# A change to a kernel

A Trainium2 kernel in Tile. Each change is traced through the code before it is run; then its result is given, and at the end why.

## The inputs

From the reference program:

~~~python
kernel_name = 'mk_conv_seq_d2_conv_nhwc96_6575f0'
~~~

The reference program's inputs, by name, type and shape:

~~~text
x: float32 [4, 128, 96, 96]
L0_conv_g_w: float32 [64, 128]
L0_conv_g_b: float32 [64]
L0_conv_theta_w: float32 [64, 128]
L0_conv_theta_b: float32 [64]
L0_conv_phi_w: float32 [64, 128]
L0_conv_phi_b: float32 [64]
L0_conv_W_w: float32 [128, 64]
L0_conv_W_b: float32 [128]
L0_conv_bn_gamma: float32 [128]
L0_conv_bn_beta: float32 [128]
L0_conv_bn_mean: float32 [128]
L0_conv_bn_var: float32 [128]
L1_conv_g_w: float32 [64, 128]
L1_conv_g_b: float32 [64]
L1_conv_theta_w: float32 [64, 128]
L1_conv_theta_b: float32 [64]
L1_conv_phi_w: float32 [64, 128]
L1_conv_phi_b: float32 [64]
L1_conv_W_w: float32 [128, 64]
L1_conv_W_b: float32 [128]
L1_conv_bn_gamma: float32 [128]
L1_conv_bn_beta: float32 [128]
L1_conv_bn_mean: float32 [128]
L1_conv_bn_var: float32 [128]
~~~

## The kernel

This version passes the check below. Parts that the changes do not touch are left out, as marked.

~~~python
from contextlib import ExitStack
import concourse.bass as bass
import concourse.tile as tile
from concourse import mybir
from concourse.bass import ts
from concourse.masks import make_identity
from concourse._compat import with_exitstack
F32 = mybir.dt.float32
I32 = mybir.dt.int32
AF = mybir.ActivationFunctionType
ALU = mybir.AluOpType
AX = mybir.AxisListType
PSUM = bass.MemoryType.PSUM
P = 128
B, C, CI, H, W = 4, 128, 64, 96, 96
HW = H * W
NK = (H // 2) * (W // 2)
QT = 512
NQ = HW // QT
KT = 128
NKT = NK // KT
GT = 6
CC = 4 * W
MC = 384
NMC = NK // MC
BN_EPS = 1e-5
PARAMS = ["g_w", "g_b", "theta_w", "theta_b", "phi_w", "phi_b", "W_w", "W_b",
          "bn_gamma", "bn_beta", "bn_mean", "bn_var"]
PT = 2 * QT
NP = HW // PT
KB = 2
NB = NKT // KB
FIRST = 6
KEYS = (15, 17, 31)
THETAS = 5
TURNS, HALVES, INVERT = (8, 4), (12, 2), (13, 6)
NORM, PROJECT = (1, 10), (3, 12)
SQ = 32
EXPS = 7
WARM = (5, 3)
CYCLE = 2 * NB
ORDER = ((0, 0), (1, 0), (0, 1), (2, 0), (1, 1), (3, 0), (2, 1), (3, 1))
SHIFT = 35.0
SUM_MIN, SUM_MAX = 1e-20, 1e30
@with_exitstack
def shifted_blocks(ctx: ExitStack, tc: tile.TileContext, x: bass.AP, layers, out: bass.AP, flag):
    nc = tc.nc
    const = ctx.enter_context(tc.tile_pool(name="const", bufs=1))
    prep = ctx.enter_context(tc.tile_pool(name="prep", bufs=1))
    xp = ctx.enter_context(tc.tile_pool(name="xp", bufs=3))
    kvp = ctx.enter_context(tc.tile_pool(name="kvp", bufs=2))
    work = ctx.enter_context(tc.tile_pool(name="work", bufs=2))
    ps_sc = ctx.enter_context(tc.tile_pool(name="ps_sc", bufs=2, space=PSUM))
    ps_av = ctx.enter_context(tc.tile_pool(name="ps_av", bufs=1, space=PSUM))
    ps_misc = ctx.enter_context(tc.tile_pool(name="ps_misc", bufs=2, space=PSUM))
# ... lines 56 to 58 left out
    ident = const.tile([P, P], F32, name="ident")
    make_identity(nc, ident)
    eps = const.tile([P, 1], F32, name="eps")
    nc.vector.memset(eps, BN_EPS)
    nshift = const.tile([P, 1], F32, name="nshift")
    nc.vector.memset(nshift, -SHIFT)
    ones = const.tile([P, CI], F32, name="ones")
    nc.vector.memset(ones, 1.0)
    notes = const.tile([P, len(ORDER) * NP + 1, 2], F32, name="notes")
    nc.vector.memset(notes, 0.0)
    limits = const.tile([P, 2], F32, name="limits")
    for i, limit in enumerate((SUM_MAX, 1.0 / SUM_MIN)):
        nc.vector.memset(limits[:, i : i + 1], limit)
    def load_x(b, n=6):
        xt = xp.tile([C, HW], F32, tag="x", name=f"x_{b}")
        src = x[b].rearrange("c h w -> c (h w)")
        for i in range(n):
            nc.sync.dma_start(out=xt[:, ts(i, HW // n)], in_=src[:, ts(i, HW // n)])
        return xt
    def as_row(src):
        return src.rearrange("(o c) -> o c", o=1)
    def transposed(src, rows, cols, name, ps=None):
        if ps is None:
            ps = ps_misc.tile([P, QT], F32, tag="misc", name=f"{name}_ps")
        nc.tensor.transpose(ps[:cols, :rows], src, ident[:rows, :rows])
        t = const.tile([cols, rows], F32, name=name)
        nc.vector.tensor_copy(t, ps[:cols, :rows])
        return t
    def turned(dst, src):
        squares = [(i, j) for i in range(src.shape[0] // SQ) for j in range(src.shape[1] // SQ)]
        def step(some):
            for i, j in some:
                nc.vector.transpose(dst[ts(j, SQ), ts(i, SQ)], src[ts(i, SQ), ts(j, SQ)])
        return [lambda n=n: step(squares[n : n + 4]) for n in range(0, len(squares), 4)]
    class Layer:
        def __init__(self, l, p):
            self.l, self.p, self.col = l, p, {}
        def load_gphi(self, engines):
            self.gphi_nat = prep.tile([2 * CI, C], F32, name=f"gphi_nat_{self.l}")
            for i, key in enumerate(("g", "phi")):
                engines[i].dma_start(out=self.gphi_nat[ts(i, CI), :], in_=self.p[f"{key}_w"])
        def load_theta(self, engine):
            self.theta_nat = prep.tile([CI, C], F32, name=f"theta_nat_{self.l}")
            engine.dma_start(out=self.theta_nat, in_=self.p["theta_w"])
        def load_W(self, engine):
            self.W_nat = prep.tile([C, CI], F32, name=f"W_nat_{self.l}")
            engine.dma_start(out=self.W_nat, in_=self.p["W_w"])
            self.g_b = prep.tile([C, CI], F32, name=f"g_b_{self.l}")
            engine.dma_start(out=self.g_b, in_=self.p["g_b"].partition_broadcast(C))
        def make_std(self):
            self.std = prep.tile([C, 1], F32, name=f"std_{self.l}")
            nc.scalar.activation(self.std, self.col["bn_var"], AF.Sqrt, bias=eps)
        def make_gphi(self):
            self.gphi = transposed(self.gphi_nat, 2 * CI, C, f"gphiT_{self.l}")
        def make_theta(self, ps=None):
            self.theta = transposed(self.theta_nat, CI, C, f"thetaT_{self.l}", ps=ps)
        def make_scale(self):
            nc.vector.reciprocal(self.inv, self.std)
            nc.vector.tensor_mul(self.inv, self.inv, self.col["bn_gamma"])
            nc.vector.tensor_scalar(self.W_bn, self.W_nat, self.inv, None, ALU.mult)
        def steps_gphi(self):
            self.gphi = const.tile([C, 2 * CI], F32, name=f"gphiT_{self.l}")
            return turned(self.gphi, self.gphi_nat)
        def steps_theta(self):
            self.theta = const.tile([C, CI], F32, name=f"thetaT_{self.l}")
            return turned(self.theta, self.theta_nat)
        def steps_W(self):
            self.W = const.tile([2 * CI, C], F32, name=f"WT_{self.l}")
            self.W_bn = prep.tile([C, CI], F32, name=f"W_bn_{self.l}")
            self.inv = prep.tile([C, 1], F32, name=f"inv_{self.l}")
            twice = lambda: nc.scalar.copy(self.W[CI:, :], self.W[:CI, :])
            return [self.make_scale] + turned(self.W[:CI, :], self.W_bn) + [twice, self.make_shift]
        def make_shift(self):
            nc.vector.tensor_mul(self.g_b, self.g_b, self.W_bn)
            through = prep.tile([C, 1], F32, name=f"through_{self.l}")
            nc.vector.tensor_reduce(through, self.g_b, AX.X, ALU.add)
            shift = const.tile([C, 1], F32, name=f"shift_{self.l}")
            nc.vector.tensor_sub(shift, self.col["W_b"], self.col["bn_mean"])
            nc.vector.scalar_tensor_tensor(
                shift, shift, self.inv, self.col["bn_beta"], op0=ALU.mult, op1=ALU.add
            )
            nc.vector.tensor_add(shift, shift, through)
            self.shift = shift
    def columns(wanted, name, engine):
        rows = prep.tile([SQ, C], F32, name=f"rows_{name}")
# ... lines 144 to 148 left out
        def make(ps=None):
            if ps is None:
                cols = const.tile([C, SQ], F32, name=f"cols_{name}")
                for step in turned(cols, rows):
                    step()
            else:
                cols = transposed(rows[: len(wanted), :], len(wanted), C, f"cols_{name}", ps=ps)
            for i, (w, key) in enumerate(wanted):
                w.col[key] = cols[:, i : i + 1]
        return make
    def two_banks(name):
        return [ps_misc.tile([P, QT], F32, tag="misc", name=f"{name}_{i}") for i in range(2)]
    def crosswise(part, take):
        def half(step):
            for c in range(2):
                for i in range(2):
                    out, lhsT, rhs = part(i, ts(i ^ step, CI), c)
                    nc.tensor.matmul(out, lhsT=lhsT, rhs=rhs, start=step == 0, stop=step == 1)
        return (lambda: half(0)), (lambda: half(1)), take
    class Block:
        def __init__(self, xt, w, store, name):
            self.xt, self.w, self.store, self.name = xt, w, store, name
        def begin_keys(self):
            name = self.name
            self.gphi = kvp.tile([P, NK], F32, tag="gphi", name=f"gphi_{name}", bufs=1)
            self.phi = kvp.tile([P, NK], F32, tag="phi", name=f"phi_{name}")
            self.gT = kvp.tile([P, NKT, CI], F32, tag="gT", name=f"gT_{name}")
            self.centre = kvp.tile([P, 1], F32, tag="centre", name=f"centre_{name}")
        def chunk(self, k, rows):
            first, height, left, width = ((0, 8, 0, 64), (8, 8, 0, 64), (0, 16, 64, 32))[k % 3]
            first += k // 3 * 16
            pixels = self.xt[rows, :].rearrange("p (h w) -> p h w", w=W)
            return pixels[:, first : first + height, left : left + width]
        def pool(self, k, ps):
            w = self.chunk(k, slice(0, CI)).shape[2] // 2
            nc.vector.tensor_reduce(
                self.gphi[:, ts(k, KT)].rearrange("p (h w) -> p h w", w=w),
                ps.rearrange("p (h a w b) -> p h w a b", a=2, b=2, w=w),
                AX.XY,
                ALU.max,
            )
        def products(self, k, ps, upper=True, lower=True):
            pixels = self.chunk(k, slice(0, P))
            n = pixels.shape[1] // 2
            some = slice(0 if upper else n, 2 * n if lower else n)
            cols = slice(0 if upper else QT // 2, QT if lower else QT // 2)
            for c in range(2):
                nc.tensor.matmul(
                    ps[ts(c, CI), cols], lhsT=self.w.gphi[:, ts(c, CI)],
                    rhs=pixels[:, some, :], start=True, stop=True,
                )
        def banks(self, j):
            if j % 2 == 0:
                return two_banks(f"gphi_ps_{self.name}_{j}")
            ps = ps_sc.tile([P, PT], F32, tag="sc", name=f"gphi_ps_{self.name}_{j}")
            return [ps[:, ts(i, QT)] for i in range(2)]
        def pooled(self, j):
            pss = self.banks(j)
            for step in (self.products, self.pool):
                for i in range(2):
                    step(j * KB + i, pss[i])
        def pooled_first(self, between):
            pss = self.banks(0) + self.banks(1)
            self.products(0, pss[0])
            self.products(2, pss[2], lower=False)
            between()
            self.pool(0, pss[0])
            self.products(1, pss[1])
            self.pool(1, pss[1])
            self.products(2, pss[2], upper=False)
            self.products(3, pss[3])
            return pss[2:]
        def chunks(self, j):
            pss = two_banks(f"gphi_ps_{self.name}_{j}")
            def part(i, rows, c):
                return (
                    pss[i][ts(c, CI), :], self.w.gphi[rows, ts(c, CI)],
                    self.chunk(j * KB + i, rows),
                )
            def take():
                for i in range(2):
                    self.pool(j * KB + i, pss[i])
            return crosswise(part, take)
        def centring(self, n):
            centre, gphi = self.centre, self.gphi
            nc.vector.tensor_reduce(centre[CI:, :], gphi[CI:, : n * KT], AX.X, ALU.add)
            nc.vector.tensor_scalar(
                centre[CI:, :], centre[CI:, :], -1.0 / (n * KT), None, ALU.mult
            )
        def centred(self, keys):
            nc.scalar.activation(
                self.phi[CI:, keys], self.gphi[CI:, keys], AF.Identity, bias=self.centre[CI:, :]
            )
        def copied(self, keys):
            nc.scalar.copy(self.phi[:CI, keys], self.phi[CI:, keys])
        def batch(self, j):
            self.centred(ts(j, KB * KT))
            self.copied(ts(j, KB * KT))
        def square(self, i, k):
            tiles = ts(i, GT)
            g = self.gphi[:CI, :].rearrange("p (t k) -> p t k", k=KT)
            for c in range(CI // 32):
                nc.vector.transpose(
                    self.gT[ts(k, 32), tiles, ts(c, 32)], g[ts(c, 32), tiles, ts(k, 32)]
                )
    class Pair:
        def __init__(self, blk, p, number):
            self.blk, self.p, self.number = blk, p, number
            self.name = f"{blk.name}_{p}"
            self.es = {}
            self.last = number == len(ORDER) * NP - 1
        def theta(self, ps):
            for h in range(2):
                nc.tensor.matmul(
                    ps[ts(h, CI), :], lhsT=self.blk.w.theta,
                    rhs=self.blk.xt[:, ts(2 * self.p + h, QT)], start=True, stop=True,
                )
        def theta_alone(self):
            pss = two_banks(f"theta_ps_{self.name}")
            def make():
                for c in range(2):
                    for r in range(2):
                        nc.tensor.matmul(
                            pss[r][ts(c, CI), :], lhsT=self.blk.w.theta[ts(r, CI), :],
                            rhs=self.blk.xt[ts(r, CI), ts(2 * self.p + c, QT)],
                            start=True, stop=True,
                        )
            def take():
                self.take_theta(pss[0])
                nc.vector.tensor_add(self.th, self.th, pss[1])
            return make, take
        def take_theta(self, ps):
            self.th = work.tile([P, QT], F32, tag="theta", name=f"theta_{self.name}", bufs=3)
            nc.scalar.activation(self.th, ps, AF.Identity, bias=self.blk.w.col["theta_b"])
        def scores(self, k):
            ps = ps_sc.tile([P, PT], F32, tag="sc", name=f"sc_{self.name}_{k}")
            for c in range(2):
                for h in range(2):
                    nc.tensor.matmul(
                        ps[ts(c, CI), ts(h, QT)],
                        lhsT=self.blk.phi[ts(h, CI), ts(2 * k + c, CI)],
                        rhs=self.th[ts(h, CI), :], start=True, stop=True,
                    )
            e = work.tile([P, PT], F32, tag="exp", name=f"exp_{self.name}_{k}", bufs=EXPS)
            nc.scalar.activation(e, ps, AF.Exp, bias=nshift)
            self.es[k] = e
        def add_up(self, k):
            e = self.es[k]
            if k == 1:
                self.sum = work.tile([P, PT], F32, tag="sum", name=f"sum_{self.name}")
                nc.vector.tensor_add(self.sum, self.es[0], e)
            elif k > 1 and not (self.last and k == NKT - 1):
                nc.vector.tensor_add(self.sum, self.sum, e)
        def values(self, k):
            if k == 0:
                self.av = ps_av.tile([P, PT], F32, tag="av", name=f"av_{self.name}")
# ... lines 305 to 312 left out
            if k == NKT - 1 and not self.last:
                self.halves = work.tile([P, PT], F32, tag="halves", name=f"halves_{self.name}")
                nc.scalar.copy(self.halves, self.av)
        def last_denominators(self):
            n = QT // 2
            self.rc, dens = self.sum[:, :QT], []
            for i in range(2):
                den = ps_sc.tile([P, PT], F32, tag="sc", name=f"den_last_ps_{i}")[:, :n]
                for part in (self.sum, self.es[NKT - 1]):
                    for h in range(2):
                        nc.tensor.matmul(
                            den[ts(h, CI), :], lhsT=ones,
                            rhs=part[:, h * QT + i * n : h * QT + (i + 1) * n],
                            start=part is self.sum, stop=part is not self.sum,
                        )
                dens.append(den)
            for i in (0, 1):
                for k in range(n // P):
                    nc.vector.reciprocal(
                        self.rc[:, ts(i * n // P + k, P)], dens[i][:, ts(k, P)]
                    )
                if i == 0:
                    self.sum_up(dens[1], 0, 1)
            self.sum_up(dens[0], 0, 0)
            for i in range(2):
                self.sum_up(self.rc[:, ts(i, n)], 1, i)
        def sum_up(self, src, what, i):
            n = self.number + i
            nc.scalar.activation(
                self.th[:, : src.shape[1]], src, AF.Identity, accum_out=notes[:, n, what : what + 1]
            )
        def turn(self, h):
            if h == 0:
                self.turned = work.tile(
                    [P, QT], F32, tag="turned", name=f"turned_{self.name}"
                )
                self.parts = work.tile(
                    [P, SQ], F32, tag="parts", name=f"parts_{self.name}", bufs=1
                )
            nc.vector.transpose(self.turned, self.sum[:, ts(h, QT)])
            nc.vector.tensor_reduce(
                self.parts[:, ts(h, QT // SQ)],
                self.turned.rearrange("p (b k) -> p b k", k=SQ), AX.X, ALU.add,
            )
        def invert(self):
            four = work.tile(
                [SQ, P // SQ, SQ], F32, tag="four", name=f"four_{self.name}", bufs=1
            )
            both = work.tile([SQ, 2, SQ], F32, tag="both", name=f"both_{self.name}", bufs=1)
# ... lines 362 to 369 left out
            n = QT // SQ
            for h in range(2):
                row = self.turned[h * CI : h * CI + 1, :]
                nc.sync.dma_start(
                    out=row.rearrange("o (b k) -> o b k", k=SQ), in_=both[ts(h, n), 1, :]
                )
            for h in range(2):
                row = self.turned[h * CI : h * CI + 1, :]
                nc.sync.dma_start(
                    out=self.rc[ts(h, CI), :],
                    in_=row.unsqueeze(1).to_broadcast([1, CI, QT]),
                )
        def add_halves(self):
            self.y = self.halves[:, :QT]
            nc.vector.tensor_add(self.y, self.y, self.halves[:, QT:])
        def normalise(self):
            nc.vector.tensor_mul(self.y, self.y, self.rc)
        def multiply(self):
            self.pss = two_banks(f"W_ps_{self.name}")
            for c in range(2):
                for h in range(2):
                    nc.tensor.matmul(
                        self.pss[h][ts(c, CI), :], lhsT=self.blk.w.W[ts(h, CI), ts(c, CI)],
                        rhs=self.y[ts(h, CI), :], start=True, stop=True,
                    )
        def add(self):
            cols = ts(self.p, PT)
            here = self.blk.xt[:, cols]
# ... lines 398 to 414 left out
        def finish(self, check, result):
            n = QT // 2
            good = check()
            y = work.tile([P, PT], F32, tag="halves", name=f"halves_{self.name}")
# ... lines 419 to 422 left out
            last = ps_sc.tile([P, PT], F32, tag="sc", name=f"W_ps_{self.name}")
# ... lines 424 to 435 left out
            both = slice(2 * self.p * QT, 2 * (self.p + 1) * QT)
            def part(full, i):
                return full.rearrange("p (h i n) -> p h i n", h=2, i=2)[:, :, i, :]
            for i in range(2):
# ... lines 440 to 445 left out
                nc.sync.dma_start(out=part(self.blk.store[:, both], i), in_=here)
    def thetas(both):
        pss = two_banks(f"theta_ps_{both[0].name}")
        def part(i, rows, c):
            pair = both[i]
            return (
                pss[i][ts(c, CI), :], pair.blk.w.theta[rows, :],
                pair.blk.xt[rows, ts(2 * pair.p + c, QT)],
            )
        def take():
            for i in range(2):
                both[i].take_theta(pss[i])
        return crosswise(part, take)
    ws = [Layer(l, p) for l, p in enumerate(layers)]
# ... lines 460 to 467 left out
    other_cols = columns(
        [(w, key) for w in ws for key in rest] + [(ws[1], "theta_b")], "other", nc.sync
    )
    ws[0].load_W(nc.sync)
    ws[1].load_gphi((nc.sync, nc.sync))
    ws[1].load_theta(nc.sync)
    ws[1].load_W(nc.sync)
    blocks = []
    for b, l in ORDER:
        store = out[b].rearrange("c h w -> c (h w)") if l else None
        blocks.append(Block(None, ws[l], store, f"{b}_{l}"))
    def begin(n):
        blocks[n].xt = xs[ORDER[n][0]]
        blocks[n].begin_keys()
    pairs = [Pair(blk, p, n * NP + p) for n, blk in enumerate(blocks) for p in range(NP)]
    total = len(pairs) * NB
    warm = ps_av.tile([P, PT], F32, tag="av", name="warm_ps")
    def busy(n):
        for i in range(n):
            nc.tensor.matmul(warm[:, :P], lhsT=ident, rhs=ident, start=True, stop=True)
    begin(0)
    b0 = blocks[0]
    busy(WARM[0])
# ... lines 491 to 495 left out
    for j in range(1, FIRST):
# ... lines 497 to 502 left out
        if j == 3:
            th = ps_sc.tile([P, PT], F32, tag="sc", name="theta_ps_0")[:, :QT]
# ... lines 505 to 515 left out
    after = {8: [other_cols]}
    for i, step in enumerate(ws[0].steps_W()):
        after[10 + i] = [step]
    steps = ws[1].steps_gphi() + ws[1].steps_theta() + ws[1].steps_W()
    for i, step in enumerate(steps):
        after[CYCLE + i // 3 * CYCLE + (2, 7, 11)[i % 3]] = [step]
    keys = {2 * j: (0, FIRST + j) for j in range(NB - FIRST)}
    squares = {k: [(1, k)] for k in range(4)} | {5: [(2, k) for k in range(4)]}
    spreads, centres = {}, {}
    for n in range(1, len(blocks)):
        cycle = (n - 1) * NP * NB // CYCLE * CYCLE
        for j in range(NB):
            t = cycle + KEYS[j % len(KEYS)] + j // len(KEYS) * CYCLE
            keys[t] = (n, j)
            if j == 0:
                centres[t + 2] = blocks[n]
            if j % len(KEYS) == len(KEYS) - 1:
                spreads[t + 2] = (blocks[n], j // len(KEYS))
# ... lines 534 to 540 left out
    for t in range(total + 1):
        q, s = 2 * (t // CYCLE), t % CYCLE
        even, odd = pairs[q : q + 2] if t < total else (None, None)
        first, second, take = None, *pending
        pending = (None, None)
        if t in keys:
            n, i = keys[t]
            if n and i == 0:
                begin(n)
            first, *pending = blocks[n].chunks(i)
        elif t < total and s == (THETAS if q else THETAS + 1):
# ... lines 552 to 557 left out
        elif gone and s in PROJECT:
# ... lines 559 to 566 left out
        for i in range(KB):
            if t < total:
                pairs[now].scores(j * KB + i)
# ... lines 570 to 573 left out
        for i in range(KB):
            if t < total:
                pairs[now].add_up(j * KB + i)
            if i == 0 and take:
# ... lines 578 to 604 left out
        if t in centres:
            centres[t].centring(KB)
        for i, k in squares.get(t, []):
            b0.square(i, k)
        for k in range(KT // 32):
            if t - k in spreads:
                blk, i = spreads[t - k]
                if k == 0:
                    blk.centred(ts(i, GT * KT))
                if k == 1:
                    blk.copied(ts(i, GT * KT))
                blk.square(i, k)
        for step in after.pop(t, []):
            step()
    assert not after
    good = const.tile([P, 2], F32, name="good")
    def check():
        ps = ps_sc.tile([P, PT], F32, tag="sc", name="good_ps")[:1, :1]
        nc.vector.tensor_reduce(good, notes.rearrange("p n w -> p w n"), AX.X, ALU.add)
        nc.vector.tensor_tensor(good, good, limits, op=ALU.is_le)
        for i in range(2):
            nc.tensor.matmul(
                ps, lhsT=ones[:, :1], rhs=good[:, i : i + 1], start=i == 0, stop=i == 1
            )
        return ps
    def result(ps):
        nc.vector.tensor_scalar(flag, ps, 2 * P - 0.5, None, ALU.is_lt)
    pairs[-1].finish(check, result)
@with_exitstack
def general_blocks(ctx: ExitStack, tc: tile.TileContext, x: bass.AP, layers, out: bass.AP):
    nc = tc.nc
    const = ctx.enter_context(tc.tile_pool(name="const", bufs=1))
    prep = ctx.enter_context(tc.tile_pool(name="prep", bufs=2))
    xp = ctx.enter_context(tc.tile_pool(name="xp", bufs=2))
    yp = ctx.enter_context(tc.tile_pool(name="yp", bufs=1))
    kvp = ctx.enter_context(tc.tile_pool(name="kvp", bufs=2))
    work = ctx.enter_context(tc.tile_pool(name="work", bufs=3))
    ps_max = ctx.enter_context(tc.tile_pool(name="ps_max", bufs=3, space=PSUM))
    ps_sc = ctx.enter_context(tc.tile_pool(name="ps_sc", bufs=2, space=PSUM))
    ps_av = ctx.enter_context(tc.tile_pool(name="ps_av", bufs=2, space=PSUM))
    ps_misc = ctx.enter_context(tc.tile_pool(name="ps_misc", bufs=1, space=PSUM))
    ident = const.tile([P, P], F32, name="ident")
    make_identity(nc, ident)
    eps = const.tile([P, 1], F32, name="eps")
    nc.vector.memset(eps, BN_EPS)
    def load_x(b):
        xt = xp.tile([C, HW], F32, tag="x", name=f"x_{b}")
        src = x[b].rearrange("c h w -> c (h w)")
        n = 6
        for i in range(n):
            nc.sync.dma_start(out=xt[:, ts(i, HW // n)], in_=src[:, ts(i, HW // n)])
        return xt
    def as_column(src):
        return src.rearrange("(c o) -> c o", o=1)
    def column(src, name):
        t = const.tile([src.shape[0], 1], F32, name=name)
        nc.scalar.dma_start(out=t, in_=as_column(src))
        return t
    def transposed(src, rows, cols, name):
        ps = ps_misc.tile([P, QT], F32, tag="misc", name=f"{name}_ps")
        nc.tensor.transpose(ps[:cols, :rows], src, ident[:rows, :rows])
        t = const.tile([cols, rows], F32, name=name)
        nc.vector.tensor_copy(t, ps[:cols, :rows])
        return t
    def load_layer(l, p):
        w = {}
        for name, pair in (("theta", ("theta", "theta")), ("gphi", ("g", "phi"))):
            nat = prep.tile([2 * CI, C], F32, tag="wnat", name=f"{name}_nat_{l}")
            bias = const.tile([2 * CI, 1], F32, name=f"{name}_b_{l}")
# ... lines 674 to 683 left out
        std = const.tile([C, 1], F32, name=f"std_{l}")
        nc.scalar.activation(std, var, AF.Sqrt, bias=eps)
        inv = const.tile([C, 1], F32, name=f"inv_{l}")
        nc.vector.reciprocal(inv, std)
        nc.vector.tensor_mul(inv, inv, gamma)
        shift = const.tile([C, 1], F32, name=f"shift_{l}")
# ... lines 690 to 692 left out
        W_nat = prep.tile([C, CI], F32, tag="Wnat", name=f"W_nat_{l}")
        nc.scalar.dma_start(out=W_nat, in_=p["W_w"])
        W_bn = prep.tile([C, CI], F32, tag="Wbn", name=f"W_bn_{l}")
# ... lines 696 to 698 left out
    def keys_and_values(xt, w, name):
        gphi = kvp.tile([P, NK], F32, tag="gphi", name=f"gphi_{name}")
        phi1 = kvp.tile([CI + 1, NK], F32, tag="phi1", name=f"phi1_{name}")
        gT = kvp.tile([P, NKT, 2 * CI], F32, tag="gT", name=f"gT_{name}")
        nc.gpsimd.memset(phi1[CI:, :], 1.0)
        nc.gpsimd.memset(gT[:, :, CI:], 1.0)
        def pooled(r):
            ps = ps_sc.tile([P, QT], F32, tag="sc", name=f"gphi_ps_{name}_{r}")
# ... lines 707 to 709 left out
            full = work.tile([P, CC], F32, tag="full", name=f"full_{name}_{r}")
            nc.scalar.activation(full, ps[:, :CC], AF.Identity, bias=w["gphi_b"])
            half = work.tile([P, CC // 2], F32, tag="half", name=f"half_{name}_{r}")
# ... lines 713 to 720 left out
        def spread(i):
            keys = ts(i, GT * KT)
            nc.scalar.copy(phi1[:CI, keys], gphi[CI:, keys])
            ps = ps_max.tile([P, QT], F32, tag="mx", name=f"gT_ps_{name}_{i}")
            for j in range(GT):
                nc.tensor.transpose(
                    ps[:, ts(j, CI)], gphi[:CI, ts(i * GT + j, KT)], ident[:CI, :CI]
                )
            nc.vector.tensor_copy(
                gT[:, ts(i, GT), :CI],
                ps[:, : GT * CI].rearrange("p (t c) -> p t c", c=CI),
            )
        per = GT * KT * 4 // CC
# ... lines 734 to 739 left out
    def stage1(xt, w, phis, name):
        th = work.tile([P, QT], F32, tag="theta", name=f"theta_{name}")
        mx = work.tile([P, QT // P, NMC], F32, tag="mxs", name=f"mx_{name}")
        nm = work.tile([P, QT // P], F32, tag="nm", name=f"nm_{name}")
        def theta():
            ps = ps_misc.tile([P, QT], F32, tag="misc", name=f"theta_ps_{name}")
            nc.tensor.matmul(ps, lhsT=w["theta"], rhs=xt, start=True, stop=True)
            nc.scalar.activation(th, ps, AF.Identity, bias=w["theta_b"])
        def pair(a, c):
            pss = []
            for h in range(2):
                ps = ps_max.tile([P, QT], F32, tag="mx", name=f"max_ps_{name}_{a}_{c + h}")
# ... lines 752 to 763 left out
        def negmax():
            nc.vector.tensor_reduce(nm, mx, AX.X, ALU.max, negate=True)
        def row():
            ps = ps_misc.tile([P, QT], F32, tag="misc", name=f"m_ps_{name}")
            for a in range(QT // P):
                nc.tensor.transpose(ps[:1, ts(a, P)], nm[:, a : a + 1], ident)
            nc.scalar.copy(th[CI : CI + 1, :], ps[:1, :])
        steps = {0: theta}
# ... lines 772 to 776 left out
        steps[n] = negmax
        steps[n + 2] = row
        return th, steps
    def finish(av, xt, w, dst, store, name):
        rc = work.tile([CI, QT], F32, tag="rc", name=f"rc_{name}")
        y = work.tile([CI, QT], F32, tag="y", name=f"y_{name}")
        def recip(i):
            nc.vector.reciprocal(rc[:, ts(i, P)], av[CI:, ts(i, P)])
        def norm():
            nc.vector.tensor_mul(y, av[:CI, :], rc)
        def project():
            ps = ps_misc.tile([P, QT], F32, tag="misc", name=f"W_ps_{name}")
            nc.tensor.matmul(ps, lhsT=w["W"], rhs=y, start=True, stop=True)
            nc.vector.scalar_tensor_tensor(
                dst, ps, w["shift"], xt, op0=ALU.add, op1=ALU.add
            )
            if store is not None:
                nc.sync.dma_start(out=store, in_=dst)
        steps = {i: (lambda i=i: recip(i)) for i in range(QT // P)}
        steps[QT // P] = norm
        steps[QT // P + 2] = project
        return steps
    def run(steps):
        for s in sorted(steps):
            steps[s]()
    def stage2(th, phi1, gT, hooks, name):
        av = ps_av.tile([P, QT], F32, tag="av", name=f"av_{name}")
        es = {}
        def scores(k):
            ps = ps_sc.tile([P, QT], F32, tag="sc", name=f"sc_{name}_{k}")
            nc.tensor.matmul(
                ps, lhsT=phi1[:, ts(k, KT)], rhs=th[: CI + 1, :], start=True, stop=True
            )
            e = work.tile([P, QT], F32, tag="exp", name=f"exp_{name}_{k}", bufs=4)
            nc.scalar.activation(e, ps, AF.Exp)
            es[k] = e
# ... lines 813 to 823 left out
    def block(xt, w, yt, store, name):
        gphi, phi1, gT = keys_and_values(xt, w, name)
        phis = (phi1, gphi)
        th, first = stage1(xt[:, ts(0, QT)], w, phis, f"{name}_0")
        run(first)
        ending = {}
        for i in range(NQ):
# ... lines 831 to 839 left out
            else:
                dst = work.tile([C, QT], F32, tag="out", name=f"out_{tag}")
# ... lines 842 to 845 left out
    xt = load_x(0)
    ws = [load_layer(l, p) for l, p in enumerate(layers)]
    for b in range(B):
        nxt = load_x(b + 1) if b + 1 < B else None
        yt = yp.tile([C, HW], F32, tag="y1", name=f"y1_{b}")
        block(xt, ws[0], yt, None, f"{b}_0")
        block(yt, ws[1], None, out[b].rearrange("c h w -> c (h w)"), f"{b}_1")
        xt = nxt
def nonlocal_blocks(tc: tile.TileContext, x: bass.AP, layers, out: bass.AP):
    with tc.tile_pool(name="flag", bufs=1) as pool:
        flag = pool.tile([1, 1], I32, name="flag")
        shifted_blocks(tc, x, layers, out, flag)
        bad = tc.nc.values_load(flag[0:1, 0:1])
        with tc.If(bad > 0):
            general_blocks(tc, x, layers, out)
_INS = ["x"] + [f"L{l}_conv_{p}" for l in range(2) for p in PARAMS]
_OUTS = [((B, C, H, W), "float32")]
def kernel(**inputs):
# ... lines 864 to 870 left out
    for name in _INS:
        a = _np.ascontiguousarray(inputs[name])
        arrays[f"in_{name}_dram"] = a
        args[name] = nc.dram_tensor(f"in_{name}_dram", a.shape, _mybir.dt.from_np(a.dtype), kind="ExternalInput").ap()
    outs = []
    for i, (shape, dtype) in enumerate(_OUTS):
        dt = _mybir.dt.from_np(_np.dtype(dtype))
        outs.append(nc.dram_tensor(f"out_{i}_dram", shape, dt, kind="ExternalOutput").ap())
# ... lines 879 to 885 left out
~~~

## The check

Each version is built for the chip and then run in the instruction-level simulator with its race detector on. The run must end, and the outputs must be finite and agree with the reference within bounds. A version can fail by a data race, a semaphore race, a deadlock, NaN or inf, wrong values, a read of memory that it has not written, or a refusal by the build. The simulator fills memory that was never written with NaN and refuses most reads of bytes that still belong to an earlier tile. Tile gives a tile its slot at its first write; tiles of one tag take their slots in the order in which the code first writes them, while other ready work may be reordered; a deadlock over slots is found when the kernel is built.

## Change 1, to the kernel above

~~~diff
--- before.py
+++ after.py
@@ -31,12 +31,20 @@
 KB = 2
 NB = NKT // KB
 FIRST = 6
-KEYS = (15, 17, 31)
-THETAS = 5
+UR = 16
+NU = H // UR
+UN = 4 * W
+UK = UN // 4
+UB = 2 * UK // 32
+TB = NKT // 2
+UNITS = ((15, 16, 18, 20), (25, 26, 28, 30))
+BUILD = 9
+AFTER = ((1, 1, 2, 4, 5), (1, 2, 2, 3, 4))
+THETAS = (6, 5)
 TURNS, HALVES, INVERT = (8, 4), (12, 2), (13, 6)
-NORM, PROJECT = (1, 10), (3, 12)
+NORM, PROJECT = (1, 10), (3, 13)
 SQ = 32
-EXPS = 7
+EXPS = 6
 WARM = (5, 3)
 CYCLE = 2 * NB
 ORDER = ((0, 0), (1, 0), (0, 1), (2, 0), (1, 1), (3, 0), (2, 1), (3, 1))
@@ -66,6 +74,8 @@
     nc.vector.memset(ones, 1.0)
     notes = const.tile([P, len(ORDER) * NP + 1, 2], F32, name="notes")
     nc.vector.memset(notes, 0.0)
+    stage = const.tile([P, NK], F32, name="stage")
+    sums = [const.tile([P, 2, UN], F32, name=f"sums_{i}") for i in range(2)]
     limits = const.tile([P, 2], F32, name="limits")
     for i, limit in enumerate((SUM_MAX, 1.0 / SUM_MIN)):
         nc.vector.memset(limits[:, i : i + 1], limit)
@@ -94,16 +104,16 @@
         def __init__(self, l, p):
             self.l, self.p, self.col = l, p, {}
         def load_gphi(self, engines):
-            self.gphi_nat = prep.tile([2 * CI, C], F32, name=f"gphi_nat_{self.l}")
+            self.gphi_nat = prep.tile([2 * CI, C], F32, tag="gphi_nat", name=f"gphi_nat_{self.l}")
             for i, key in enumerate(("g", "phi")):
                 engines[i].dma_start(out=self.gphi_nat[ts(i, CI), :], in_=self.p[f"{key}_w"])
         def load_theta(self, engine):
-            self.theta_nat = prep.tile([CI, C], F32, name=f"theta_nat_{self.l}")
+            self.theta_nat = prep.tile([CI, C], F32, tag="theta_nat", name=f"theta_nat_{self.l}")
             engine.dma_start(out=self.theta_nat, in_=self.p["theta_w"])
         def load_W(self, engine):
-            self.W_nat = prep.tile([C, CI], F32, name=f"W_nat_{self.l}")
+            self.W_nat = prep.tile([C, CI], F32, tag="W_nat", name=f"W_nat_{self.l}")
             engine.dma_start(out=self.W_nat, in_=self.p["W_w"])
-            self.g_b = prep.tile([C, CI], F32, name=f"g_b_{self.l}")
+            self.g_b = prep.tile([C, CI], F32, tag="g_b", name=f"g_b_{self.l}")
             engine.dma_start(out=self.g_b, in_=self.p["g_b"].partition_broadcast(C))
         def make_std(self):
             self.std = prep.tile([C, 1], F32, name=f"std_{self.l}")
@@ -119,12 +129,29 @@
         def steps_gphi(self):
             self.gphi = const.tile([C, 2 * CI], F32, name=f"gphiT_{self.l}")
             return turned(self.gphi, self.gphi_nat)
+        def steps_mixed(self):
+            low, high = slice(0, CI), slice(CI, P)
+            g, phi = slice(0, CI), slice(CI, 2 * CI)
+            m = self.mixed = const.tile([P, 3, CI], F32, name=f"mixed_{self.l}")
+            w = self.gphi
+            def crossed():
+                nc.scalar.copy(m[low, 1, :], w[high, phi])
+                nc.scalar.copy(m[high, 2, :], w[low, g])
+                nc.scalar.copy(m[high, 1, :], w[low, phi])
+            def combined():
+                nc.vector.tensor_sub(m[low, 0, :], w[low, phi], m[low, 1, :])
+                nc.vector.tensor_sub(m[high, 0, :], m[high, 1, :], w[high, phi])
+                nc.vector.tensor_sub(m[high, 0, :], m[high, 0, :], m[high, 2, :])
+                nc.vector.tensor_sub(m[high, 1, :], m[high, 2, :], m[high, 1, :])
+                nc.vector.tensor_add(m[high, 2, :], w[high, g], m[high, 0, :])
+                nc.scalar.copy(m[low, 2, :], m[high, 0, :])
+            return [crossed, combined]
         def steps_theta(self):
             self.theta = const.tile([C, CI], F32, name=f"thetaT_{self.l}")
             return turned(self.theta, self.theta_nat)
         def steps_W(self):
             self.W = const.tile([2 * CI, C], F32, name=f"WT_{self.l}")
-            self.W_bn = prep.tile([C, CI], F32, name=f"W_bn_{self.l}")
+            self.W_bn = prep.tile([C, CI], F32, tag="W_bn", name=f"W_bn_{self.l}")
             self.inv = prep.tile([C, 1], F32, name=f"inv_{self.l}")
             twice = lambda: nc.scalar.copy(self.W[CI:, :], self.W[:CI, :])
             return [self.make_scale] + turned(self.W[:CI, :], self.W_bn) + [twice, self.make_shift]
@@ -168,12 +195,19 @@
     class Block:
         def __init__(self, xt, w, store, name):
             self.xt, self.w, self.store, self.name = xt, w, store, name
+            self.whole, self.gphi = False, stage
         def begin_keys(self):
             name = self.name
-            self.gphi = kvp.tile([P, NK], F32, tag="gphi", name=f"gphi_{name}", bufs=1)
             self.phi = kvp.tile([P, NK], F32, tag="phi", name=f"phi_{name}")
             self.gT = kvp.tile([P, NKT, CI], F32, tag="gT", name=f"gT_{name}")
             self.centre = kvp.tile([P, 1], F32, tag="centre", name=f"centre_{name}")
+        def keys_of(self, k, c, h):
+            if self.whole:
+                return self.phi[ts(h, CI), ts(2 * k + c, CI)]
+            plane = h if k < TB else 1 - h
+            return self.planes()[ts(h, CI), plane, ts(2 * (k % TB) + c, CI)]
+        def planes(self):
+            return self.phi.rearrange("p (i n) -> p i n", i=2)
         def chunk(self, k, rows):
             first, height, left, width = ((0, 8, 0, 64), (8, 8, 0, 64), (0, 16, 64, 32))[k % 3]
             first += k // 3 * 16
@@ -251,6 +285,122 @@
                 nc.vector.transpose(
                     self.gT[ts(k, 32), tiles, ts(c, 32)], g[ts(c, 32), tiles, ts(k, 32)]
                 )
+    class Unit:
+        def __init__(self, blk, u):
+            self.blk, self.u, self.name = blk, u, f"{blk.name}_{u}"
+            self.s = stage[:, : 4 * UN].rearrange("p (i n) -> p i n", i=4)
+            self.keys = stage[:, 4 * UN : 4 * UN + 4 * UK]
+            self.half = stage[:CI, 4 * UN + 4 * UK :].rearrange("p (c n) -> p c n", c=2)
+        def pixels(self, i, rows):
+            some = self.blk.xt[rows, ts(self.u, UR * W)]
+            return some.rearrange("p (c i n) -> p c i n", c=2, i=2)[:, :, i, :]
+        def build(self):
+            low, high = slice(0, CI), slice(CI, P)
+            one, two = sums
+            nc.sync.dma_start(out=one, in_=self.pixels(0, slice(0, P)))
+            nc.sync.dma_start(out=two[high], in_=self.pixels(1, low))
+            for dst, src in (
+                (one[high], self.pixels(0, low)), (two[high], one[high]),
+                (one[low], self.pixels(1, low)),
+            ):
+                nc.gpsimd.dma_start(out=dst, in_=src, accum_op=ALU.add)
+            nc.sync.dma_start(out=self.half, in_=two[high, :, UN // 2 :])
+        def build_rest(self):
+            low, high = slice(0, CI), slice(CI, P)
+            two = sums[1]
+            nc.sync.dma_start(out=two[low], in_=self.pixels(1, high))
+            nc.gpsimd.dma_start(out=two[low], in_=two[high], accum_op=ALU.add)
+        def both(self, *some):
+            for c in range(2):
+                for bank, lhsT, rhs in some:
+                    nc.tensor.matmul(
+                        bank[ts(c, CI), :UN], lhsT=lhsT, rhs=rhs[:, c, :], start=True, stop=True
+                    )
+        def part(self, lhsT, rhs, i):
+            for c in range(2):
+                nc.tensor.matmul(
+                    self.pss[i][ts(c, CI), ts(i, UN // 2)], lhsT=lhsT, rhs=rhs[:, c, :],
+                    start=True, stop=True,
+                )
+        def first(self):
+            self.pss = two_banks(f"unit_ps_{self.name}")
+            self.A, self.B = (ps[:, :UN] for ps in self.pss)
+            low, high, w = slice(0, CI), slice(CI, P), self.blk.w.gphi
+            self.both(
+                (self.pss[0], w[low, :CI], self.pixels(1, low)),
+                (self.pss[1], w[high, :CI], self.pixels(1, high)),
+            )
+            nc.scalar.copy(self.s[:, 0, :], self.A)
+        def first_sum(self):
+            nc.vector.tensor_add(self.s[:, 1, :], self.s[:, 0, :], self.B)
+        def second(self):
+            self.part(self.blk.w.mixed[CI:, 0, :], sums[1][CI:, :, : UN // 2], 0)
+        def second_rest(self):
+            self.part(self.blk.w.mixed[:CI, 2, :], self.half, 1)
+        def second_sum(self):
+            for i in range(2):
+                dst, cols = self.s[:, 0, ts(i, UN // 2)], ts(i, UN // 2)
+                nc.vector.tensor_add(dst, dst, self.pss[i][:, cols])
+        def third(self):
+            m = self.blk.w.mixed
+            self.both(
+                (self.pss[0], m[CI:, 1, :], sums[0][CI:]),
+                (self.pss[1], m[:CI, 0, :], sums[0][:CI]),
+            )
+        def third_sum(self):
+            nc.vector.tensor_add(self.s[:, 3, :], self.s[:, 0, :], self.A)
+            nc.vector.tensor_sub(self.s[:, 2, :], self.B, self.s[:, 3, :])
+            nc.vector.tensor_sub(self.s[:, 0, :], self.B, self.s[:, 0, :])
+        def fourth(self):
+            m = self.blk.w.mixed
+            self.both(
+                (self.pss[0], m[:CI, 1, :], sums[1][:CI]),
+                (self.pss[1], m[CI:, 2, :], self.pixels(0, slice(CI, P))),
+            )
+        def fourth_sum(self):
+            nc.vector.tensor_add(self.s[:, 3, :], self.s[:, 3, :], self.A)
+            nc.vector.tensor_add(self.s[:, 0, :], self.s[:, 0, :], self.B)
+        def pool(self, i):
+            nc.vector.tensor_reduce(
+                self.keys[:, ts(i, 2 * UK)].rearrange("p (h w) -> p h w", w=W // 2),
+                self.s[:, ts(i, 2), :].rearrange(
+                    "p i (h a w b) -> p (i h) w a b", a=2, b=2, w=W // 2
+                ),
+                AX.XY,
+                ALU.max,
+            )
+        def centring(self):
+            centre = self.blk.centre
+            nc.vector.tensor_reduce(centre[:CI, :], self.keys[:CI, 2 * UK :], AX.X, ALU.add)
+            nc.vector.tensor_scalar(
+                centre[:CI, :], centre[:CI, :], -1.0 / (2 * UK), None, ALU.mult
+            )
+            nc.scalar.copy(centre[CI:, :], centre[:CI, :])
+        def parts(self):
+            b = self.u * UB
+            while b < (self.u + 1) * UB:
+                n = min((self.u + 1) * UB, (b // TB + 1) * TB) - b
+                yield b - self.u * UB, n, b // TB, b % TB
+                b += n
+        def spread(self):
+            src = self.keys[:, 2 * UK :].rearrange("p (b k) -> p b k", k=32)
+            planes = self.blk.planes().rearrange("p i (t k) -> p i t k", k=KT)
+            for m, n, k, t in self.parts():
+                dst = planes[:, :, t : t + n, ts(k, 32)]
+                nc.scalar.activation(
+                    dst[:, 0], src[:, m : m + n, :], AF.Identity, bias=self.blk.centre
+                )
+                for h in range(2):
+                    nc.scalar.copy(dst[ts(1 - h, CI), 1], dst[ts(h, CI), 0])
+        def square(self, side):
+            src = self.keys[ts(side, CI), : 2 * UK].rearrange("p (b k) -> p b k", k=32)
+            for m, n, k, t in self.parts():
+                t += side * TB
+                for c in range(CI // 32):
+                    nc.vector.transpose(
+                        self.blk.gT[ts(k, 32), t : t + n, ts(c, 32)],
+                        src[ts(c, 32), m : m + n, :],
+                    )
     class Pair:
         def __init__(self, blk, p, number):
             self.blk, self.p, self.number = blk, p, number
@@ -280,15 +430,14 @@
         def take_theta(self, ps):
             self.th = work.tile([P, QT], F32, tag="theta", name=f"theta_{self.name}", bufs=3)
             nc.scalar.activation(self.th, ps, AF.Identity, bias=self.blk.w.col["theta_b"])
-        def scores(self, k):
+        def scores(self, k, rowwise=False):
             ps = ps_sc.tile([P, PT], F32, tag="sc", name=f"sc_{self.name}_{k}")
-            for c in range(2):
-                for h in range(2):
-                    nc.tensor.matmul(
-                        ps[ts(c, CI), ts(h, QT)],
-                        lhsT=self.blk.phi[ts(h, CI), ts(2 * k + c, CI)],
-                        rhs=self.th[ts(h, CI), :], start=True, stop=True,
-                    )
+            for i in range(4):
+                h, c = divmod(i, 2) if rowwise else (i % 2, i // 2)
+                nc.tensor.matmul(
+                    ps[ts(c, CI), ts(h, QT)], lhsT=self.blk.keys_of(k, c, h),
+                    rhs=self.th[ts(h, CI), :], start=True, stop=True,
+                )
             e = work.tile([P, PT], F32, tag="exp", name=f"exp_{self.name}_{k}", bufs=EXPS)
             nc.scalar.activation(e, ps, AF.Exp, bias=nshift)
             self.es[k] = e
@@ -344,7 +493,7 @@
         def turn(self, h):
             if h == 0:
                 self.turned = work.tile(
-                    [P, QT], F32, tag="turned", name=f"turned_{self.name}"
+                    [P, QT], F32, tag="turned", name=f"turned_{self.name}", bufs=1
                 )
                 self.parts = work.tile(
                     [P, SQ], F32, tag="parts", name=f"parts_{self.name}", bufs=1
@@ -367,17 +516,18 @@
             nc.vector.reciprocal(both[:, 1, :], both[:, 0, :])
             nc.vector.tensor_reduce(notes[:SQ, self.number, :], both, AX.X, ALU.add)
             self.rc = self.halves[:, QT:]
-            n = QT // SQ
-            for h in range(2):
-                row = self.turned[h * CI : h * CI + 1, :]
+            n = QT // SQ // 2
+            first = CI + self.number % 2 * SQ
+            for i in range(4):
+                row = stage[first + i : first + i + 1, NK - UN :][:, : QT // 2]
                 nc.sync.dma_start(
-                    out=row.rearrange("o (b k) -> o b k", k=SQ), in_=both[ts(h, n), 1, :]
-                )
-            for h in range(2):
-                row = self.turned[h * CI : h * CI + 1, :]
+                    out=row.rearrange("o (b k) -> o b k", k=SQ), in_=both[ts(i, n), 1, :]
+                )
+            for i in range(4):
+                row = stage[first + i : first + i + 1, NK - UN :][:, : QT // 2]
                 nc.sync.dma_start(
-                    out=self.rc[ts(h, CI), :],
-                    in_=row.unsqueeze(1).to_broadcast([1, CI, QT]),
+                    out=self.rc[ts(i // 2, CI), ts(i % 2, QT // 2)],
+                    in_=row.unsqueeze(1).to_broadcast([1, CI, QT // 2]),
                 )
         def add_halves(self):
             self.y = self.halves[:, :QT]
@@ -469,9 +619,6 @@
         [(w, key) for w in ws for key in rest] + [(ws[1], "theta_b")], "other", nc.sync
     )
     ws[0].load_W(nc.sync)
-    ws[1].load_gphi((nc.sync, nc.sync))
-    ws[1].load_theta(nc.sync)
-    ws[1].load_W(nc.sync)
     blocks = []
     for b, l in ORDER:
         store = out[b].rearrange("c h w -> c (h w)") if l else None
@@ -487,6 +634,7 @@
             nc.tensor.matmul(warm[:, :P], lhsT=ident, rhs=ident, start=True, stop=True)
     begin(0)
     b0 = blocks[0]
+    b0.whole = True
     busy(WARM[0])
     ws[0].make_gphi()
     busy(WARM[1])
@@ -513,24 +661,51 @@
     for k in range(KT // 32):
         b0.square(0, k)
     xs[1] = load_x(1)
-    after = {8: [other_cols]}
+    after = {8: [other_cols], 9: ws[0].steps_mixed()}
     for i, step in enumerate(ws[0].steps_W()):
         after[10 + i] = [step]
-    steps = ws[1].steps_gphi() + ws[1].steps_theta() + ws[1].steps_W()
+    after[9] += [lambda: ws[1].load_gphi((nc.sync, nc.sync)), lambda: ws[1].load_theta(nc.sync)]
+    after[16] = [lambda: ws[1].load_W(nc.sync)]
+    steps = [lambda i=i: late_steps("gphi", i) for i in range(4)]
+    steps += [lambda i=i: late_steps("mixed", i) for i in range(2)]
+    steps += [lambda i=i: late_steps("theta", i) for i in range(2)]
+    steps += [lambda i=i: late_steps("W", i) for i in range(5)]
+    made = {}
+    def late_steps(what, i):
+        if i == 0:
+            made[what] = getattr(ws[1], f"steps_{what}")()
+        made[what][i]()
     for i, step in enumerate(steps):
         after[CYCLE + i // 3 * CYCLE + (2, 7, 11)[i % 3]] = [step]
     keys = {2 * j: (0, FIRST + j) for j in range(NB - FIRST)}
     squares = {k: [(1, k)] for k in range(4)} | {5: [(2, k) for k in range(4)]}
-    spreads, centres = {}, {}
+    stages, tails = {}, {}
+    def later(t, step):
+        tails.setdefault(t, []).append(step)
     for n in range(1, len(blocks)):
         cycle = (n - 1) * NP * NB // CYCLE * CYCLE
-        for j in range(NB):
-            t = cycle + KEYS[j % len(KEYS)] + j // len(KEYS) * CYCLE
-            keys[t] = (n, j)
-            if j == 0:
-                centres[t + 2] = blocks[n]
-            if j % len(KEYS) == len(KEYS) - 1:
-                spreads[t + 2] = (blocks[n], j // len(KEYS))
+        for u in range(NU):
+            unit = Unit(blocks[n], u)
+            at = [cycle + u // 2 * 2 * CYCLE // 2 + i for i in UNITS[u % 2]]
+            for i, t in enumerate(at):
+                assert t not in stages
+                stages[t] = (unit, i)
+            if u == 0:
+                later(cycle + BUILD, lambda n=n: begin(n))
+                later(cycle + BUILD, unit.build)
+                later(cycle + BUILD, unit.build_rest)
+            else:
+                later(free[0], unit.build)
+                later(free[1], unit.build_rest)
+            free = at[2:]
+            when = [at[3] + i for i in AFTER[u % 2]]
+            later(when[0], lambda unit=unit: unit.pool(1))
+            if u == 0:
+                later(when[0], unit.centring)
+            later(when[1], lambda unit=unit: unit.pool(0))
+            later(when[2], unit.spread)
+            for i in range(2):
+                later(when[3 + i], lambda unit=unit, i=i: unit.square(i))
     loads = {4 * NB + 7: 2, 31 * NB + 6: 3}
     late = len(pairs) - 2
     ends = {
@@ -543,12 +718,16 @@
         even, odd = pairs[q : q + 2] if t < total else (None, None)
         first, second, take = None, *pending
         pending = (None, None)
+        unit, stage_of = stages.get(t, (None, None))
+        assert unit is None or (t not in keys and second is None)
         if t in keys:
             n, i = keys[t]
-            if n and i == 0:
-                begin(n)
             first, *pending = blocks[n].chunks(i)
-        elif t < total and s == (THETAS if q else THETAS + 1):
+        elif unit:
+            first = (unit.first, unit.second, unit.third, unit.fourth)[stage_of]
+            second = unit.second_rest if stage_of == 1 else None
+            take = (unit.first_sum, unit.second_sum, unit.third_sum, unit.fourth_sum)[stage_of]
+        elif t < total and s == THETAS[q > 0]:
             if q < late:
                 first, *pending = thetas(pairs[q + 1 : q + 3])
             else:
@@ -566,7 +745,7 @@
                 xs[loads[t]] = load_x(loads[t])
         for i in range(KB):
             if t < total:
-                pairs[now].scores(j * KB + i)
+                pairs[now].scores(j * KB + i, rowwise=stage_of == 1 and i == 1)
             if i == 0 and first:
                 first()
         if second:
@@ -574,7 +753,7 @@
         for i in range(KB):
             if t < total:
                 pairs[now].add_up(j * KB + i)
-            if i == 0 and take:
+            if i == (stage_of == 1) and take:
                 take()
         if t == 0:
             b0.batch(FIRST - 1)
@@ -602,21 +781,13 @@
                 even.normalise()
         if t == total - 1:
             odd.last_denominators()
-        if t in centres:
-            centres[t].centring(KB)
         for i, k in squares.get(t, []):
             b0.square(i, k)
-        for k in range(KT // 32):
-            if t - k in spreads:
-                blk, i = spreads[t - k]
-                if k == 0:
-                    blk.centred(ts(i, GT * KT))
-                if k == 1:
-                    blk.copied(ts(i, GT * KT))
-                blk.square(i, k)
+        for step in tails.pop(t, []):
+            step()
         for step in after.pop(t, []):
             step()
-    assert not after
+    assert not after and not tails
     good = const.tile([P, 2], F32, name="good")
     def check():
         ps = ps_sc.tile([P, PT], F32, tag="sc", name="good_ps")[:1, :1]
~~~

### Trace

1. Hunks in order.
- Constants: `UN`=384, `UK`=96, `UB`=6, `TB`=9, `NU`=6; `EXPS` 7→6; `PROJECT` (3,13); `THETAS` (6,5).
- New const tiles `stage` [128,2304] and two `sums` [128,2,384].
- `prep` weights share one tag per kind, one slot each.
- `steps_mixed` builds `mixed` [128,3,64].
- `Block.gphi` becomes `stage`; `keys_of` and `planes` are added.
- `Unit`: accumulating DMAs, matmuls into two `misc` banks, sums in `stage`.
- `scores` gains an order switch.
- `turned` gets bufs=1; `invert` bounces through `stage` rows.
- Layer 1 loads move later; the schedule gains `stages` and `tails`.

2. SBUF, bytes per partition.
- `xp` is 3×36864 = 110592. `kvp` is phi 18432 + gT 9216 + centre 64 = 27712.
- `work` with printed tags: theta 6144, exp 6×4096 = 24576, sum 8192, halves 8192, turned 2048, parts 128, four 512, both 256. That gives 50048.
- Const: `stage` 9216, `sums` 6144, `mixed` 1536, ident 512, ones 256, notes 608, weights 2×1280 = 2560, small tiles about 400. That gives about 21230.
- Prep is about 3000. The total is about 212600, against about 208 KiB.
- Net growth is +6144 +1536 −4096 −2048 −1792 (shared prep) = −256, with `stage` replacing the gphi tag. The footprint does not exceed the passing one.

3. `stage` regions. `s` is columns 0..1535 and `keys` is 1536..1919. `half` is 1920..2303 on partitions 0..63, shape [64,2,192]. The `invert` rows are partitions 64..67 or 96..99, columns 1920..2111, width... `NK - UN` = 1920 and `[:, :256]` gives 1920..2175, disjoint from `half` by partition.
- Does `invert` overwrite block 0's pooled phi (partitions 64+, tiles 15 and 16)? `keys` puts chunks(8) at t=4. The first `invert` is at s=13 (or s=6 of the next cycle). Block 0's `batch` lines are left out.
- `Unit.build` of block 1 is at t=9 and writes `half` after the `squares` at t=5, which read g tiles 12..17. `first` writes `s` at t=15. Both follow block 0's printed reads.

4. Algebra. Let x1,x2 be the low and high channels, a = `pixels(0)`, b = `pixels(1)`. G1,G2,F1,F2 are the g and phi weight halves.
- `one[low]` = x1a+x1b. `one[high]` = x2a+x1a. `two[high]` = x1b+x2a+x1a =: T. `two[low]` = x2b+T.
- m[low,1] = F2. m[low,0] = F1−F2. m[high,0] = F1−F2−G1 =: M. m[high,1] = G1−F1. m[high,2] = G2+M. m[low,2] = M.
- s0 = G1x1b. s1 = G1x1b+G2x2b, which is g(b).
- After `second_sum`, s0 = G1x1b + M·T. Columns 0..191 come from bank 0 and columns 192..383 from bank 1 via `half`.
- In `third`, A = (G1−F1)(x2a+x1a) and B = (F1−F2)(x1a+x1b).
- s3 = s0+A has x1a: M+G1−F1 = −F2, x2a: −F2, x1b: F1−F2.
- s2 = B−s3 = F1x1a+F2x2a, which is phi(a).
- s0 = B−s0 has x1a: G1, x1b: 0, x2a: −M. Adding (G2+M)x2a gives g(a).
- s3 + F2(x2b+T) = F1x1b+F2x2b, which is phi(b). All four products come out right.

5. Key layout. Each c half covers 8 image rows, and a, b are 4 rows each. `pool(0)` gives g in keys 0..191 and `pool(1)` gives phi in 192..383, on partition half c.
- `parts`: u=0 yields (0,6,0,0). u=1 yields (0,3,0,6),(3,3,1,0). u=5 yields (0,6,3,3). The 36 blocks fill k 0..3 × t 0..8 completely.
- Plane 0 half h holds side-h keys, and plane 1 half h holds side 1−h.
- For k<9, `keys_of` gives h=0 plane 0 (side 0) and h=1 plane 1 (side 0). For k≥9 both give side 1.
- `square(side)` writes gT tile t+9·side at partitions 32k, which matches the key order.
- `centre` is the same on both halves, so softmax is unchanged by it.

6. Schedule. For n=1, cycle=0. Stages are 15,16,18,20 / 25,26,28,30, then +18 per two units.
- In s terms these are 15,16,0,2,7,8,10,12. `THETAS` 5/6 and `PROJECT` 3,13 avoid them.
- `thetas` leaves a pending half for s=6 (s=7 when q=0, where t=7 has no unit), so the assert holds.
- The last tail is 66+4 = 70, before block 1 starts at t=81. For n=2, cycle=72 and the first build is at 81. For n=7, cycle=486, ending at 556 < 567.

7. Reuse of `sums` and `keys`.
- The next `build` is a tail at `third`'s t. It rewrites `one`, `two[high]` and `half`, all read already. `fourth` reads only `two[low]`, which `build_rest` rewrites at `fourth`'s own t, afterwards.
- `build_rest` reads `two[high]` of the same new unit.
- Unit 0 pools at 21 and squares at 24, 25. Unit 1's `first` writes `s` at 25 and its pools come at 31, 32. Unit 1's `pool(0)` at 32 precedes unit 2's `first` at 33, and its squares at 33, 34 precede the pool at 39.

8. Is x final before it is read?
- Block 2 = (0,1) builds at t=81. Block 0's last pair ends at t=80 and is the even pair of cycle 4 (t=72..89). Its projection falls about t=93.
- Unit u reads pixels 1536u..1536(u+1). Unit 0 needs pairs 0 and 1. Unit 5 (pair 8) builds at 72+36+18 = 126, which is late enough.
- Block 4 = (1,1) has cycle 234 and needs block 1, finished near 175. Block 7 needs block 5, which ends at 486. Its unit 0 builds at 495 on early pairs and unit 5 at 540.
- Block 3 needs xs[2], loaded at t=43. Block 5 needs xs[3], loaded at 285, with cycle 324.

9. Layer 1 weights. The 13 steps run at 20,25,29,38,43,47,...; `mixed` is done at 47 and W at 92.
- `steps_W` returns 1 + 2 + 2 = 5 steps (8 squares in groups of 4), gphi 4 steps and theta 2 steps, which matches the ranges.
- Block 2's `first` is at 87, and its projections come after 162.
- Shared slots: `load_W` at 16 follows layer 0's steps at 10..14. `W_bn_1` is written after `make_shift` of layer 0. No slot wait points forward.

10. PSUM `misc` slots. A unit holds both banks from 15 to 20 (s=15..2) and from 25 to 30 (s=7..12). Other users sit at s=3, 5–6 and 13.
- The thetas `take` at s=6 precedes s=7.
- The PROJECT branch is left out, so the time of its take is not visible. An s=13 or 14 take precedes 15.

11. Row tiles. The Trainium skill, "PSUM — Partial Sum Buffer", states that different row tiles must not write one bank at once.
- Within `both`, the two row halves go to different banks.
- Bank 0 gets low rows in `first`, high in `second`, high in `third`, low in `fourth`. Bank 1 gets high, low, low, high. Each change of row half follows an engine read of that bank, which orders it.
- With `rowwise`, bank h of the score tile still receives only row half h.

12. Operand legality.
- Every two-SBUF-input op in `combined` starts both inputs on one partition.
- `third_sum` takes one PSUM input per op.
- Accumulating DMAs are on GpSimd, as "DMA: Bandwidth & Descriptors" requires, and source and destination are disjoint.
- `EXPS`=6 depends on the lag of `values`, whose lines are left out.

13. Forecast. No fault was found in the algebra, the layout or the schedule. The riskiest new access is `build` rewriting `sums` and `half` in mid-unit, which `free = at[2:]` closes by placing it after their last reads. The remaining risks are the tight SBUF total, the exp slots and extra rounding from the cancellation. A pass is expected.

Verdict before the run: it passes the check (chance of passing: 72 in 100).

### Result

The version passed the check. It also gave the right result on a Trainium2 chip.

## Why change 1 passed

A near version failed with a data race:

~~~text
PsumBankConflict: PSUM bank conflict (core 0): PE WRITE(unit_ps_1_0_0_0_765) and the earlier PE WRITE(unit_ps_1_0_0_0_765) both use PSUM bank 7, partitions 0-31, and nothing orders them: the earlier instruction is PE instruction #328 and engine PE is only synchronized with PE instructions through #315. PSUM collision: two Tensor Engine matmuls from different row tiles (stationary operands at SBUF partitions 64 and 0, tiling mode 64x64) write the same PSUM bank quadrant (partitions 0-63 and 0-63) without ordering. The PE array runs different row tiles of one tiling mode concurrently; on trn2 this is NRT error 1004 (PSUM_COLLISION) at 4 or more fp32 columns per matmul and silently wrong sums a [cut]
~~~

From that version to this one:

~~~diff
--- before.py
+++ after.py
@@ -320,5 +320,5 @@
             for c in range(2):
                 nc.tensor.matmul(
-                    self.pss[0][ts(c, CI), ts(i, UN // 2)], lhsT=lhsT, rhs=rhs[:, c, :],
+                    self.pss[i][ts(c, CI), ts(i, UN // 2)], lhsT=lhsT, rhs=rhs[:, c, :],
                     start=True, stop=True,
                 )
@@ -339,5 +339,7 @@
             self.part(self.blk.w.mixed[:CI, 2, :], self.half, 1)
         def second_sum(self):
-            nc.vector.tensor_add(self.s[:, 0, :], self.s[:, 0, :], self.A)
+            for i in range(2):
+                dst, cols = self.s[:, 0, ts(i, UN // 2)], ts(i, UN // 2)
+                nc.vector.tensor_add(dst, dst, self.pss[i][:, cols])
         def third(self):
             m = self.blk.w.mixed
~~~

The most fragile place is `part`. `second` takes its stationary operand from `mixed[CI:, 0, :]` (partition 64) and `second_rest` from `mixed[:CI, 2, :]` (partition 0). These are two row tiles. Only the four matmuls of one `scores` call stand between them, and no engine reads the unit's banks in that gap.

The deciding rule comes from the Trainium skill, "PSUM — Partial Sum Buffer": different row tiles must not write one bank at the same time unless software orders them. The message agrees with it.

`self.pss[i][ts(c, CI), ts(i, UN // 2)]` keeps the rule. `second` writes bank 0, `second_rest` writes bank 1, and `second_sum` reads `self.pss[i][:, cols]` to match. Every other change of row half on a bank of the unit follows a read of that bank: the `nc.scalar.copy` of `A`, `first_sum` or `third_sum`.

The near version wrote `self.pss[0]` for both parts. Its message names `unit_ps_1_0_0_0`, the first bank of unit 0 of block `1_0`, bank 7, with stationary operands at partitions 64 and 0. That pair is likely `second` and `second_rest`. Their disjoint columns, 0..191 and 192..383, did not separate them. At 192 columns per matmul, the page and the message both give error 1004 on a chip (not run for that version).

The trace in hindsight. The forecast was right. Step 11 decided it: it placed `second` in bank 0 and `second_rest` in bank 1, and found a read before each change of row half. Step 13 named `build` as the riskiest access, but the near version's failure points to `part`.

Steps 3, 8, 10 and 12 rested partly on left-out lines: block 0's `batch` calls, the PROJECT branch and the lag of `values`. Step 2 used estimates for prep and the small tiles. The result settles that the SBUF total fits, that six exp slots build without deadlock, and that the cancellation rounding stays within bounds for these inputs.

To carry over. When a change splits one product into matmuls whose stationary operands start at partitions 0 and 64, list per PSUM bank which row half writes in turn. Each change of half within one bank quadrant and one tiling mode needs a separate bank or something that orders the writes (a read of the bank that PE waits for, another wait of PE that covers the earlier matmul, or an explicit drain), and disjoint columns do not count.
